# A change to a kernel

A Trainium2 kernel in raw Bass. Each change is traced through the code before it is run; then its result is given, and at the end why.

## The inputs

The reference program's inputs, by name, type and shape:

~~~text
x: float32 [4, 512, 256]
ctx_1024: float32 [4, 512, 256]
mask_1x1xSxS2_bf1: bool [1, 1, 512, 512]
mask_BxSxS2_ik1: int32 [4, 512, 512]
mask_BxS2_bf0: bool [4, 512]
L0_attn_w_q: float32 [16, 16, 16]
L0_attn_w_k: float32 [16, 16, 16]
L0_attn_w_v: float32 [16, 16, 16]
L0_xattn_Wv: float32 [16, 16]
L0_xattn_Wk: float32 [16, 16]
L0_xattn_Wq: float32 [16, 16]
L0_xattn_Wo: float32 [256, 256]
L0_xattn_bo: float32 [256]
L0_ffn_sim_matrix: float32 [256, 16]
L0_ffn_gates: float32 [16]
L0_ffn_q_proj: float32 [16, 256, 64]
L0_ffn_k_proj: float32 [16, 256, 64]
L0_ffn_v_proj: float32 [16, 256, 64]
L0_ffn_o_proj: float32 [16, 64, 256]
L1_attn_Wq: float32 [256, 256]
L1_attn_Wkv: float32 [512, 256]
L1_attn_Wo: float32 [256, 256]
L1_xattn_Wq: float32 [256, 256]
L1_xattn_bq: float32 [256]
L1_xattn_Wk: float32 [256, 256]
L1_xattn_bk: float32 [256]
L1_xattn_Wv: float32 [256, 256]
L1_xattn_bv: float32 [256]
L1_xattn_Wo: float32 [256, 256]
L1_xattn_bo: float32 [256]
L1_ffn_W_fc: float32 [1024, 256]
L1_ffn_ln_w: float32 [1024]
L1_ffn_ln_b: float32 [1024]
L1_ffn_W_proj: float32 [256, 1024]
L2_attn_Wqkv: float32 [256, 768]
L2_attn_bqkv: float32 [768]
L2_attn_gamma_q: float32 [256]
L2_attn_beta_q: float32 [256]
L2_attn_gamma_k: float32 [256]
L2_attn_beta_k: float32 [256]
L2_attn_Wo: float32 [256, 256]
L2_attn_bo: float32 [256]
L2_xattn_Wq: float32 [1024, 256]
L2_xattn_bq: float32 [1024]
L2_xattn_Wk: float32 [1024, 256]
L2_xattn_bk: float32 [1024]
L2_xattn_Wv: float32 [1024, 256]
L2_xattn_bv: float32 [1024]
L2_xattn_Wo: float32 [256, 1024]
L2_xattn_bo: float32 [256]
L2_ffn_rms_w: float32 [256]
L2_ffn_gate_w: float32 [8, 256]
L2_ffn_W1: float32 [8, 256, 1024]
L2_ffn_b1: float32 [8, 1024]
L2_ffn_W2: float32 [8, 1024, 256]
L2_ffn_b2: float32 [8, 256]
L3_attn_Wqkv: float32 [256, 768]
L3_attn_Wout: float32 [256, 256]
L3_attn_bout: float32 [256]
L3_xattn_W: float32 [256, 256]
L3_xattn_b: float32 [256]
L3_xattn_D: float32 [1, 256]
L3_ffn_hasher_w: float32 [32, 256]
L3_ffn_keys: float32 [64, 32]
L3_ffn_values_down: float32 [64, 256, 32]
L3_ffn_values_up: float32 [64, 32, 256]
L3_ffn_scale: float32 [1]
~~~

## The kernel

This version passes the check below. Parts that the changes do not touch are left out, as marked.

~~~python
from contextlib import ExitStack, contextmanager
import concourse.bass as bass
import numpy as np
from concourse import mybir
F32 = mybir.dt.float32
BF16 = mybir.dt.bfloat16
F32R = mybir.dt.float32r
I32 = mybir.dt.int32
U32 = mybir.dt.uint32
U8 = mybir.dt.uint8
ALU = mybir.AluOpType
ACT = mybir.ActivationFunctionType
AX = mybir.AxisListType
B, T, D, P = 4, 512, 256, 128
NT, NC = T // P, D // P
H, HD, PITCH = 16, D // 16, 32
GROUPS = H * PITCH // P
PAIRS = H // 2
# ... lines 19 to 23 left out
EXPERTS, HIDDEN_CHUNKS = 8, F // P
MIX, MIXD = 16, 64
SLOTS, SLOTD = 64, 32
BANK = 512
BANKS = 8
# ... lines 29 to 31 left out
MASKED = -1e30
SEMS = 36
WIDTHS = {
# ... lines 35 to 51 left out
CONSTS = [("ident", P), ("causal", BANK), ("gather", PITCH), ("scatter", GROUPS * P), ("guard8", 1), ("guard6", 1), ("ones_k", 1), ("iota", 64), ("ones", P), ("upto", P), ("blocks", P),
# ... lines 53 to 55 left out
TILES = B * T // P + EXPERTS - 1
# ... lines 57 to 59 left out
    for name, width in fields:
# ... lines 61 to 64 left out
    return sum(width for _, width in WIDTHS[name])
ARENAS = [max(*(pack_width(n) for n in SUBLAYERS[0::2]), pack_width("L2_ffn") + 2 * EXPERT),
          max(pack_width(n) for n in SUBLAYERS[1::2])]
class Net:
    def __init__(self, nc, ctx):
        self.nc, self.ctx = nc, ctx
        self.banks = [[ctx.enter_context(nc.semaphore(f"sem_{half}_{i}")) for i in range(SEMS)] for half in range(2)]
        self.turn = 0
        self.tensors = 0
        self.psum = ctx.enter_context(nc.psum_tensor("psum", [P, BANKS, BANK], F32))
    def keep_warm(self, pe, products, bank=BANKS - 1, after=None):
        if after is not None:
            pe.wait_ge(*after)
        for _ in range(products):
            pe.matmul(self.psum[:, bank, :], self.select[:, 0, :], self.select[:, 0:BANK // P, :], start=True, stop=True)
    def sbuf(self, name, shape, dt=F32, ctx=None):
        self.tensors += 1
        return (ctx or self.ctx).enter_context(self.nc.sbuf_tensor(f"{name}_{self.tensors}", shape, dt))
    @contextmanager
    def block(self):
        mine, other = self.banks[self.turn], self.banks[1 - self.turn]
        self.turn = 1 - self.turn
        free = iter(mine)
        with self.nc.Block() as block:
            @block.gpsimd
            def _(pool):
                pool.sem_clear(range(other[0].num, other[-1].num + 1))
            yield block, lambda signals: next(free)
class Product:
    def __init__(self, engine, rows, cols, mms, out, finish, split=None):
        self.engine, self.rows, self.cols, self.mms = engine, rows, cols, mms
        self.out, self.finish, self.split = out, finish, split
# ... lines 97 to 103 left out
    src = ps[0:p.rows, 0:p.cols]
    if p.split:
        src = src.rearrange("p (a b) -> p a b", a=p.split)
    kind, *args = p.finish
    if kind == "act":
        func, bias, scale = args
        kw = {} if bias is None else {"bias": bias}
        return eng.activation(p.out, src, func, scale=scale, **kw)
# ... lines 112 to 117 left out
        table, other_out, other_table = args
# ... lines 119 to 124 left out
    return eng.scalar_tensor_tensor(out=p.out, in0=src, scalar=scalar, in1=other, op0=op0, op1=op1)
COPY = ("act", ACT.Copy, None, 1.0)
VCOPY = ("copy",)
def products(net, table, start=None):
    owner = [p.engine for p in table]
    with net.block() as (block, sem):
        product_done, act_done, dve_done = sem("product"), sem("finished"), sem("finished")
        if start is not None:
            @block.sync
            def _(sp):
                fetch(start, sp)
            @block.gpsimd
            def _(pool):
                add_bias(start, pool)
# ... lines 139 to 153 left out
        def _(act):
            for n, p in enumerate(table):
                if p.engine == "act":
                    act.wait_ge(product_done, n + 1)
                    finished(act, p, net.psum[:, n % BANKS, :]).then_inc(act_done, 1)
# ... lines 159 to 168 left out
def cols_out(engine, w, width, src, m, out, finish=COPY, rows=P, n=T, bias=None):
# ... lines 170 to 172 left out
def rows_out(engine, src, t, w, width, at, n, out, finish=COPY, bias=None, split=None):
# ... lines 174 to 176 left out
        engine, finish = "dve", ("tensor", row.rearrange("p (a b) -> p a b", a=split) if split else row, ALU.add)
    return Product(engine, P, n, summed(terms), out, finish, split)
class Norm:
    def __init__(self, net, x, xn, xc, need, parts, whole, room):
        self.net, self.x, self.xn, self.xc, self.need, self.parts, self.whole, self.room = net, x, xn, xc, need, parts, whole, room
def open_norm(norm, sem, banks):
    norm.banks = banks
    norm.stats_done, norm.mv_done, norm.guarded = sem("stats"), sem("mean and variance"), sem("variance + eps")
    norm.rstd_done, norm.xn_done, norm.turned_done = sem("1/std of a tile"), sem("normalised tile"), sem("tile turned")
    norm.high_done = sem("turned tile copied, with its high part")
# ... lines 187 to 190 left out
def wait_weights(norm, sp):
    sp.wait_ge(*norm.need)
# ... lines 193 to 202 left out
    net = norm.net
# ... lines 204 to 227 left out
def roots(norm, pool):
    for t in range(NT):
        pool.wait_ge(norm.guarded, t + 1)
        pool.tensor_tensor(norm.net.rstd[:, t:t + 1], norm.net.rstd[:, t:t + 1], norm.net.minus_half[:, 0:1], ALU.pow)\
            .then_inc(norm.rstd_done, 1)
# ... lines 233 to 235 left out
        mm = pe.transpose(norm.net.psum[:, norm.banks[t], c * P:(c + 1) * P], norm.xn[:, t, c * P:(c + 1) * P], norm.net.ident)
    mm.then_inc(norm.turned_done, 1)
def turn_rest(norm, pe, first):
    for t in range(first, NT):
        norm.net.keep_warm(pe, WARM_TAIL, bank=norm.banks[NT - 1])
        turn_tile(norm, pe, t)
# ... lines 242 to 249 left out
class Start:
    def __init__(self, x, fetches=(), bias=None):
        self.x, self.fetches, self.bias = x, fetches, bias
def fetch(start, sp):
    for signal, to, source in start.fetches:
        sp.dma_start(to, source).then_inc(signal, 16)
def add_bias(start, pool, done=None):
    if start.bias is not None:
        ins = pool.tensor_tensor(start.x[:, :, :], start.x[:, :, :], start.bias.unsqueeze(1).broadcast_to([P, NT, D]), ALU.add)
        if done is not None:
            ins.then_inc(done, 1)
def layernorm(net, x, xn, xc, bias=None, fetches=()):
    with ExitStack() as ctx:
# ... lines 263 to 265 left out
        with net.block() as (block, sem):
            stats_done, mv_done, rstd_done = sem("stats"), sem("mean and variance"), sem("1/std")
            xn_done, turned_done, guarded = sem("normalised tile"), sem("transposed chunk"), sem("variance + eps")
            bias_done = sem("bias added to a tile")
# ... lines 270 to 274 left out
            def _(pool):
# ... lines 276 to 279 left out
                if bias is not None:
                    for t in range(NT):
                        pool.wait_ge(xn_done, t + 1)
                        if t:
                            pool.wait_ge(bias_done, t)
                        pool.tensor_tensor(x[:, t, :], x[:, t, :], bias, ALU.add).then_inc(bias_done, 1)
            @block.sync
            def _(sp):
                for signal, to, source in fetches:
                    sp.dma_start(to, source).then_inc(signal, 16)
            @block.vector
            def _(dve):
# ... lines 292 to 297 left out
                for t in range(NT):
                    dve.tensor_scalar(xn[:, t, :], x[:, t, :], mv[:, t, 0:1], rstd[:, t:t + 1],
                                      ALU.subtract, ALU.mult).then_inc(xn_done, 1)
# ... lines 301 to 303 left out
            def _(pe):
                net.keep_warm(pe, WARM_LAYERNORM)
                for t in range(NT):
                    pe.wait_ge(xn_done, t + 1)
                    for c in range(NC):
                        mm = pe.transpose(net.psum[:, t, c * P:(c + 1) * P], xn[:, t, c * P:(c + 1) * P], net.ident)
                    mm.then_inc(turned_done, 1)
            @block.scalar
            def _(act):
# ... lines 313 to 355 stand in the diff
                    if t >= 2:
# ... lines 357 to 398 stand in the diff
                for t in range(NT):
                    if t + 1 < NT:
                        copy(t + 1)
                    dve.wait_ge(probs_done, t + 1)
# ... lines 403 to 420 stand in the diff
    ring = (0, 1, 2)
    outputs = 2 * PAIRS
    halves = [slice(j * STACK, (j + 1) * STACK) for j in range(2)]
    if jobs is None:
        def jobs(j, c):
            return chunk_terms(*((W["wk"], ksrc) if j else (W["wq"], qsrc)), c), None
    table = [jobs(j, c) for c in range(NC) for j in range(2)]
# ... lines 428 to 436 left out
    with ExitStack() as ctx:
        sb = lambda name, shape, dt=F32: net.sbuf(name, shape, dt, ctx=ctx)
        qs, ks = sb("qs", [P, PAIRS, T], F32R), sb("ks", [P, PAIRS, T], F32R)
        v, o = sb("v", [P, NT, H, PITCH]), sb("o", [P, GROUPS, T])
        high, low = sb("high", [P, 4, T], F32R) if norm.room is None else norm.room, sb("low", [P, 4, T], F32R)
        nmax, spread = sb("nmax", [P, PAIRS, NT, 2]), sb("spread", [P, 2, NT, P])
        first_probs, second_probs = sb("probs_even", [P, NT, 2, T]), sb("probs_odd", [P, 2, 2, T])
        inverse, wide_inverse = sb("inverse", [P, 2, NT, 4]), sb("wide_inverse", [P, NT, 4, PITCH])
        value = first_probs[:, 0:2, :, :].rearrange("p a j n -> p (a j) n")
        rotated = o
        def probs(n):
            p, kt = divmod(n, steps)
            return second_probs[:, kt % 2, :, :] if p % 2 else first_probs[:, kt, :, :]
        with net.block() as (block, sem):
            product_done, value_done, high_done, low_done = sem("product"), sem("value"), sem("high"), sem("low")
            cos_done, sin_done, zeroed = sem("times cosine"), sem("times sine"), sem("zeroed")
            placed, stacked = sem("parts in place"), sem("stacked q or k copied")
            v_done, v_copied = sem("values product"), sem("values copied")
            cleared, scores_done = sem("spread zeroed"), sem("a tile's scores, both heads")
            row_read = sem("a turn's bank read: maximum taken, or -max put into q")
            split_high, split_done, turned_done = sem("high part of -max"), sem("low part of -max"), sem("-max transposed")
            colscores_done, probs_done = sem("transposed scores"), sem("exp")
# ... lines 459 to 462 left out
            bias_done, added = sem("bias added to x"), sem("output of a tile added to x")
            open_norm(norm, sem, (3, 4, 5, 6))
            @block.sync
            def _(sp):
                fetch(start, sp)
                wait_weights(norm, sp)
# ... lines 469 to 481 left out
            def _(pe):
                def stack(p):
                    for is_k in range(2):
                        m, src = 2 * p + is_k, 2 * (p // 4) + is_k
# ... lines 486 to 726 left out
            def _(sp):
                wait_weights(norm, sp)
            @block.gpsimd
            def _(pool):
                roots(norm, pool)
# ... lines 732 to 756 left out
            def _(act):
                copy_turned(norm, act)
# ... lines 759 to 769 left out
def add_output(net, x, terms, norm):
    with net.block() as (block, sem):
        out_done, added = sem("output of a tile"), sem("output of a tile added to x")
        open_norm(norm, sem, (4, 5, 6, 7))
        @block.sync
        def _(sp):
            wait_weights(norm, sp)
        @block.gpsimd
        def _(pool):
            roots(norm, pool)
        @block.tensor
        def _(pe):
            for t in range(NT):
                for i, (lhsT, rhs) in enumerate(terms[t]):
                    mm = pe.matmul(net.psum[:, t, 0:D], lhsT, rhs, start=i == 0, stop=i == len(terms[t]) - 1)
                mm.then_inc(out_done, 1)
            turn_rest(norm, pe, 0)
        @block.scalar
        def _(act):
            copy_turned(norm, act)
        @block.vector
        def _(dve):
            for t in range(NT):
                dve.wait_ge(out_done, t + 1)
                dve.tensor_tensor(x[:, t, :], x[:, t, :], net.psum[:, t, 0:D], ALU.add).then_inc(added, 1)
                behind_tile(norm, dve, t, added)
def alternate(n):
    return "dve" if n % 2 else "act"
def copied(engine):
    return COPY if engine == "act" else VCOPY
def chunk_terms(w, src, c):
    return summed([(w[:, i * D + c * P:i * D + (c + 1) * P], src[:, i, :]) for i in range(NC)])
def L0_attn(net, W, x, xn, xc, norm, start, **_):
    with ExitStack() as ctx:
        q = net.sbuf("q", [P, NC, T], ctx=ctx)
        k = net.sbuf("k", [P, NC, T], ctx=ctx)
# ... lines 806 to 834 stand in the diff
    jobs = [(t, j) for j in range(3) for t in range(NT)]
    half = MIXD // 2
    span = [(t + 1) * P for t in range(NT)]
    values_from = 2 * NT
    with ExitStack() as ctx:
        sb = lambda name, shape, dt=F32: net.sbuf(name, shape, dt, ctx=ctx)
# ... lines 841 to 844 left out
        sig, raw, logit = sb("sig", [P, MIX]), sb("raw", [P, NT, MIX]), sb("logit", [P, NT, MIX])
# ... lines 846 to 850 left out
        nmax, total, inverse = sb("nmax", [P, NT]), sb("total", [P, NT]), sb("inverse", [P, NT])
        gate_inverse, probs_t = sb("gate_inverse", [P, NT, MIX]), sb("probs_t", [P, 2, T])
        probs, scores = (W[j].rearrange("p (t n) -> p t n", t=NT) for j in "qk")
        mixed = weighed[:, :, :, :].rearrange("p i d e -> p i (d e)").rearrange("p i (e d) -> p i e d", d=MIXD)
        mixed_c = [W[j].rearrange("p (c n) -> p c n", n=T) for j in "kv"]
        with net.block() as (block, sem):
            step, colsum_done, sim_done, raw_done, exped, sig_done = (sem("step"), sem("column sums"), sem("similarity"),
                                                                      sem("products"), sem("exp"), sem("sigmoid"))
            floor_done, root_done = sem("sums of squares kept above zero"), sem("1/norms")
            high_done, low_done, values_low = sem("high part of a matrix"), sem("low part of q's or k's matrix"), sem("low part of v's matrix")
            product_done, weighed_done, summed_done = sem("products"), sem("weighed"), sem("summed")
            rows_turned, rows_copied = sem("q or k transposed"), sem("q or k copied")
            scores_done, max_done, probs_done = sem("scores"), sem("maximum"), sem("exp of a tile")
            turned_done, copied_done, out_done = sem("exp transposed"), sem("transpose copied"), sem("p @ v")
            mixed_done, mix_turned, mix_copied = sem("mixed"), sem("half a mixed tile transposed"), sem("half a mixed tile copied")
            product_out, added = sem("output of a tile"), sem("output of a tile added to x")
            open_norm(norm, sem, (0, 1, 2, 3))
            def slot(n):
                return n % 3 if n < values_from else (n - values_from) % 2
            def output(t):
                return net.psum[:, 4 + 2 * (t % 2), 0:D]
            @block.sync
            def _(sp):
                fetch(start, sp)
                wait_weights(norm, sp)
# ... lines 876 to 965 left out
                def project(t):
                    pe.wait_ge(mix_copied, 2 * t + 2)
                    for c in range(2 * NT):
                        mm = pe.matmul(output(t), mixed_c[c // 4][:, c % 4, t * P:(t + 1) * P], W["o"][:, c * D:(c + 1) * D],
                                       start=c == 0, stop=c == 2 * NT - 1)
                    mm.then_inc(product_out, 1)
# ... lines 972 to 1010 left out
            def _(dve):
# ... lines 1012 to 1089 left out
                dve.tensor_tensor(e[:, :, :], g[:, :, :], mx[:, :].unsqueeze(2).broadcast_to([P, NT, MIX]),
                                  ALU.subtract).then_inc(exped, 1)
# ... lines 1092 to 1098 left out
                for t in range(NT):
                    maximum(t)
# ... lines 1101 to 1114 left out
def L1_xattn(net, W, x, xn, xc, cc, norm, start, **_):
    with ExitStack() as ctx:
        q = net.sbuf("q", [P, NC, T], ctx=ctx)
        k = net.sbuf("k", [P, NC, T], ctx=ctx)
        v = net.sbuf("v", [P, NT, D], ctx=ctx)
        o = net.sbuf("o", [P, NC, D, 2], ctx=ctx)
# ... lines 1121 to 1135 stand in the diff
        gamma = net.sbuf("gamma", [P, 2], ctx=ctx)
        edge = net.sbuf("edge", [P, 2, 2], ctx=ctx)
        low = net.sbuf("low", [P, F * D // P], ctx=ctx)
        shift = net.sbuf("shift", [P, F // P, P], ctx=ctx)
        with net.block() as (block, sem):
            step, sum_done = sem("step"), sem("sum over partitions")
            shift_done, bias_done = sem("norm's offsets on every column"), sem("projected offsets")
            @block.tensor
            def _(pe):
# ... lines 1145 to 1150 left out
                mm.then_inc(bias_done, 1)
            @block.vector
            def _(dve):
# ... lines 1154 to 1159 left out
                for i, w in enumerate((W["fc"], W["proj"])):
# ... lines 1161 to 1165 left out
                for i, w in enumerate((W["fc"], W["proj"])):
                    then(dve.tensor_scalar(low[:, :], w, edge[:, 1, i:i + 1], None, ALU.is_lt))
                    then(dve.scalar_tensor_tensor(out=w, in0=w, scalar=edge[:, 0, i:i + 1], in1=low[:, :],
                                                  op0=ALU.is_gt, op1=ALU.subtract))
                dve.tensor_copy(shift[:, :, :], W["ln_b"].unsqueeze(2).broadcast_to([P, F // P, P])).then_inc(shift_done, 1)
                dve.wait_ge(bias_done, 1)
                dve.tensor_copy(W["bo"], net.psum[:, 1, 0:D])
def L1_ffn(net, W, x, xn, parts, norm, start, **_):
    chunks, early = F // P, 4
    with ExitStack() as ctx:
        sb = lambda name, shape, dt=F32: net.sbuf(name, shape, dt, ctx=ctx)
# ... lines 1177 to 1180 left out
        with net.block() as (block, sem):
# ... lines 1182 to 1185 left out
            bias_done, out_done, added = sem("bias added to x"), sem("output of a tile"), sem("output of a tile added to x")
# ... lines 1187 to 1189 left out
            def output(t):
                return net.psum[:, 4 + t // 2, t % 2 * D:(t % 2 + 1) * D]
            @block.sync
            def _(sp):
                fetch(start, sp)
                wait_weights(norm, sp)
            @block.gpsimd
            def _(pool):
                pool.tensor_copy(proj[:, 0:F], W["proj"][:, 0:F]).then_inc(proj_done, 1)
                add_bias(start, pool, bias_done)
                for t in range(NT):
                    pool.wait_ge(guarded, t + 1)
                    pool.tensor_tensor(rstd[:, t:t + 1], rstd[:, t:t + 1], net.minus_half[:, 0:1], ALU.pow).then_inc(rstd_done, 1)
                roots(norm, pool)
# ... lines 1204 to 1286 left out
        sb = lambda name, shape, dt=F32: net.sbuf(name, shape, dt, ctx=ctx)
# ... lines 1288 to 1290 left out
        std, inverse = sb("std", [P, NT, 2]), sb("inverse", [P, NT, 2])
        masked, k_rows, states = sb("masked", [P, 2, 4, T]), sb("k_rows", [P, NT - 1, T]), sb("states", [P, NT - 1, T])
# ... lines 1293 to 1298 left out
            def _(sp):
                fetch(start, sp)
# ... lines 1301 to 1464 left out
        nmax = net.sbuf("nmax", [P, ring], ctx=ctx)
        total = net.sbuf("total", [P, 2, 2, NT], ctx=ctx)
        inverse = net.sbuf("inverse", [P, 2, 2, NT], ctx=ctx)
# ... lines 1468 to 1601 left out
        sb = lambda name, shape, dt=F32: net.sbuf(name, shape, dt, ctx=ctx)
# ... lines 1603 to 1609 left out
            product_done, high_done, low_done = sem("product"), sem("high part"), sem("low part, or values: bank read")
# ... lines 1611 to 1613 left out
            def _(sp):
                fetch(start, sp)
            @block.gpsimd
            def _(pool):
                add_bias(start, pool)
# ... lines 1619 to 1636 left out
            def _(act):
                for n, (p, is_k) in enumerate(jobs):
                    act.wait_ge(product_done, n + 1)
                    act.activation((k if is_k else q)[0][:, p, :], net.psum[:, n % BANKS, :], ACT.Identity,
                                   bias=(W["bk"] if is_k else W["bq"])[:, p:p + 1]).then_inc(high_done, 1)
# ... lines 1642 to 1661 left out
        sb = lambda name, shape, dt=F32: net.sbuf(name, shape, dt, ctx=ctx)
# ... lines 1663 to 1669 left out
            def _(sp):
                fetch(start, sp)
                sp.wait_ge(rows_done, NT)
                sp.dma_start(xr_d[b].rearrange("(t p) d -> p t d", p=P), xr[:, :, :]).then_inc(net.routed, 16)
            @block.gpsimd
            def _(pool):
                pool.wait_ge(mean_done, 1)
                pool.tensor_tensor(ms[:, :], ms[:, :], net.minus_half[:, 0:NT], ALU.pow).then_inc(root_done, 1)
# ... lines 1678 to 1714 left out
            def _(act):
                act.wait_ge(shifted, 1)
                act.activation(e[:, :, :], e[:, :, :], ACT.Exp).then_inc(exped, 1)
            @block.sync
            def _(sp):
                sp.wait_ge(ready, 2)
                sp.dma_start(route_d[b], route[:, :, :]).then_inc(net.routed, 16)
                sp.wait_ge(net.routed, 32)
def place_tokens(net, pos, weight, tiles_of, one_hot, rms, gates_d, xr_d, xs_d):
    cols = B * NT
    with ExitStack() as ctx:
        sb = lambda name, shape, dt=F32: net.sbuf(name, shape, dt, ctx=ctx)
        rows, routes = sb("rows", [P, cols, D]), sb("routes", [P, B, 2, NT])
        hot, spot = sb("hot", [P, cols, EXPERTS]), sb("spot", [P, cols, EXPERTS])
        counts, tiles, ends, starts = (sb(name, [P, EXPERTS]) for name in ("counts", "tiles", "ends", "starts"))
        steps, over = sb("steps", [P, cols]), sb("over", [P, EXPERTS, cols])
# ... lines 1731 to 1733 left out
            rows_loaded, pos_done = sem("rows"), sem("positions")
            @block.sync
            def _(sp):
                sp.dma_start(routes[:, :, :, :], gates_d.rearrange("b p i t -> p b i t")).then_inc(loaded, 16)
                sp.dma_start(rows[:, :, :], xr_d.rearrange("b (t p) d -> p (b t) d", p=P)).then_inc(rows_loaded, 16)
# ... lines 1739 to 1787 left out
            def _(pool):
                pool.wait_ge(pos_done, 1)
                pool.wait_ge(rows_loaded, 16)
                for c in range(cols):
                    pool.indirect_dma_start(out=xs_d[:, :], out_offset=bass.IndirectOffsetOnAxis(ap=pos[:, c:c + 1], axis=0),
                                            in_=rows[:, c, :], in_offset=None).then_inc(net.scattered, 16)
                pool.wait_ge(net.scattered, 16 * cols)
def expert_tiles(net, rms, tiles_of, one_hot, up_w, down_w, w1, w2, bias_d, xs_d, ys_d):
    with ExitStack() as ctx:
        sb = lambda name, shape, dt=F32: net.sbuf(name, shape, dt, ctx=ctx)
        rows = sb("sorted_rows", [P, TILES, D])
        bias, bias_parts = sb("bias", [P, D]), sb("bias_parts", [P, D], F32R)
# ... lines 1800 to 1803 left out
        with net.block() as (block, sem):
# ... lines 1805 to 1890 left out
            def _(act):
                act.wait_ge(bias_loaded, 16)
                act.activation(bias_parts[:, :], bias[:, :], ACT.Copy).then_inc(high_done, 1)
                def silu(i, half):
# ... lines 1895 to 1897 left out
                    for f in range(4):
                        at = EXPERT // 2 + 4 * half + f
                        ins = act.activation(ht[:, i % 2, 4 * half + f, :], net.psum[:, 2 * (i % 2) + half, f * P:(f + 1) * P], ACT.Silu,
                                             bias=up_w[i % 2][:, at:at + 1])
# ... lines 1902 to 1915 left out
            def _(dve):
                dve.wait_ge(high_done, 1)
                dve.tensor_tensor(bias_parts[32:64, :], bias[32:64, :], bias_parts[32:64, :].bitcast(F32), ALU.subtract).then_inc(low_done, 1)
                def scale(i):
# ... lines 1920 to 1934 left out
def return_tokens(net, pos, weight, ys_d, x_mid, x_late, then_fetch):
    cols = B * NT
    with ExitStack() as ctx:
        mine, all_x = net.sbuf("expert_rows", [P, cols, D], ctx=ctx), net.sbuf("all_x", [P, cols, D], ctx=ctx)
        with net.block() as (block, sem):
            x_loaded, added, stored = sem("x"), sem("added to x"), sem("x stored")
            @block.gpsimd
            def _(pool):
                for c in range(cols):
                    pool.indirect_dma_start(out=mine[:, c, :], out_offset=None, in_=ys_d[:, :],
                                            in_offset=bass.IndirectOffsetOnAxis(ap=pos[:, c:c + 1], axis=0)).then_inc(net.fetched[c // NT], 16)
            @block.vector
            def _(dve):
                dve.wait_ge(x_loaded, 16)
                for c in range(cols):
                    if c % NT == 0:
                        dve.wait_ge(net.fetched[c // NT], 16 * NT)
                    dve.scalar_tensor_tensor(out=all_x[:, c, :], in0=mine[:, c, :], scalar=weight[:, c:c + 1], in1=all_x[:, c, :],
                                             op0=ALU.mult, op1=ALU.add).then_inc(added, 1)
            @block.sync
            def _(sp):
                sp.dma_start(all_x[:, :, :], x_mid.rearrange("b (t p) d -> p (b t) d", p=P)).then_inc(x_loaded, 16)
                for n in range(B):
                    sp.wait_ge(added, NT * (n + 1))
# ... lines 1959 to 1962 left out
                for signal, to, source in then_fetch:
                    sp.dma_start(to, source).then_inc(signal, 16)
def L3_attn(net, W, x, xn, xc, norm, start, **_):
    def jobs(j, c):
        w, wr = (W["wk"], W["wkr"]) if j else (W["wq"], W["wqr"])
        return chunk_terms(w, xc, c), chunk_terms(wr, xc, c)
    softmax_heads(net, W, x, xc, xc, HD ** -0.5, True, None, norm, start, jobs=jobs, rope=(W["cos"], W["sin"]))
def L3_xattn(net, W, x, xn, xc, ct, cc, kmask, b, norm, start, **_):
# ... lines 1971 to 1999 stand in the diff
        sb = lambda name, shape, dt=F32: net.sbuf(name, shape, dt, ctx=ctx)
        hc, sim = sb("hc", [SLOTD, T]), sb("sim", [P, NT, SLOTS])
        top, index, indexf = sb("top", [P, NT, 8]), sb("index", [P, NT, 8], U32), sb("indexf", [P, NT, 8])
# ... lines 2003 to 2005 left out
        with net.block() as (block, sem):
            hashed, hash_copied, sim_done, sim_copied = sem("hash"), sem("hash copied"), sem("similarity"), sem("similarity copied")
            step, shifted, exped, ready = sem("step"), sem("values - max"), sem("exp"), sem("gates")
            turned_done, gates_copied, split_done = sem("gates transposed"), sem("gates copied"), sem("the matrix that spreads the gates")
            down_done, silu_done, spread_done, weighed = sem("down product"), sem("silu"), sem("gates spread"), sem("weighed")
            normed_added, out_done = sem("normalised x added"), sem("output product")
            @block.sync
            def _(sp):
                fetch(start, sp)
            def output(t):
                return net.psum[:, 6 + t // 2, t % 2 * D:(t % 2 + 1) * D]
            @block.tensor
            def _(pe):
# ... lines 2019 to 2030 left out
                def up(n):
                    pe.wait_ge(weighed, n + 1)
                    for t in range(NT):
                        mm = pe.matmul(output(t), hidden[:, n, t * P:(t + 1) * P], W["up"][:, n * D:(n + 1) * D],
# ... lines 2035 to 2064 left out
            def _(pool):
                pool.tensor_copy(spread[:, :], W["spread"]).then_inc(split_done, 1)
                pool.tensor_tensor(x[:, :, :], x[:, :, :], xn[:, :, :], ALU.add).then_inc(normed_added, 1)
# ... lines 2068 to 2116 left out
                    dve.scalar_tensor_tensor(out=x[:, t, :], in0=output(t), scalar=W["scale"], in1=x[:, t, :], op0=ALU.mult, op1=ALU.add)
BODIES = dict(L0_attn=L0_attn, L0_xattn=L0_xattn, L0_ffn=L0_ffn, L1_attn=L1_attn, L1_xattn=L1_xattn, L1_ffn=L1_ffn,
              L2_attn=L2_attn, L2_xattn=L2_xattn, L2_ffn=L2_ffn, L3_attn=L3_attn, L3_xattn=L3_xattn, L3_ffn=L3_ffn)
def decoder(nc, x_d, ctx_d, mask_d, kmask_d, w1_d, w2_d, bias_d, earlier_d, consts_d, select_d, packs_d, ternary_d, kept_d, out_d,
            batches=B):
    with ExitStack() as ctx:
        net = Net(nc, ctx)
        spots, width = offsets(CONSTS)
        consts = net.sbuf("consts", [P, width])
        (net.ident, net.causal, net.gather, net.scatter, net.guard8, net.guard6, net.ones_k, net.iota, net.ones, net.upto, net.blocks, net.expert_rows, net.half, net.minus_half) = (consts[:, at:at + n] for at, n in spots.values())
        net.ones_pp = net.ones
        net.ident16 = net.sbuf("narrow", [P, P], BF16)[:, :]
        narrow_halves = net.sbuf("narrow_halves", [P, 3, 2, P], BF16)
        net.half_ident, net.half_causal, net.half_causal_cols = (narrow_halves[:, i, :, :] for i in range(3))
        arenas = [net.sbuf(f"arena{i}", [P, ARENAS[i]]) for i in range(2)]
        x, xn, xc = net.sbuf("x", [P, NT, D]), net.sbuf("xn", [P, NT, D]), net.sbuf("xc", [P, NC, T])
        ct, cc = net.sbuf("ct", [P, NT, D]), net.sbuf("cc", [P, NC, T])
        net.stats, net.mv, net.rstd = net.sbuf("stats", [P, NT, 6]), net.sbuf("mean_var", [P, NT, 2]), net.sbuf("rstd", [P, NT])
        net.select = net.sbuf("select", [P, 16, P], F32R)
        spots, width = offsets(WIDTHS["L1_ffn"])
# ... lines 2137 to 2145 left out
        loaded = [ctx.enter_context(nc.semaphore(f"weights_loaded_{i}")) for i in range(2)]
# ... lines 2147 to 2149 left out
        net.up_loaded = [ctx.enter_context(nc.semaphore(f"experts_up_loaded_{i}")) for i in range(2)]
        net.down_loaded = [ctx.enter_context(nc.semaphore(f"experts_down_loaded_{i}")) for i in range(2)]
        net.routed = ctx.enter_context(nc.semaphore("routed"))
        x_loaded, ctx_loaded = (ctx.enter_context(nc.semaphore(name)) for name in ("x_loaded", "context_loaded"))
        net.scattered = ctx.enter_context(nc.semaphore("rows_in_their_places"))
        net.fetched = [ctx.enter_context(nc.semaphore(f"experts_rows_back_{n}")) for n in range(B)]
# ... lines 2156 to 2166 left out
            def _(pool):
                pool.memset(zeros, 0.0).then_inc(cleared, 1)
# ... lines 2169 to 2183 left out
            def _(dve):
                dve.wait_ge(loaded_consts, 32)
                dve.tensor_copy(net.select[:, :, :], raw_select[:, 0:16, :])
                dve.tensor_copy(net.ident16, net.ident)
                dve.tensor_copy(narrow_halves[:, :, :, :].rearrange("p a i n -> p (a i) n"), raw_select[:, 16:, :])
# ... lines 2189 to 2204 left out
                def _(pe):
                    pe.wait_ge(ctx_loaded, 16)
                    for c in range(NC):
                        for t in range(NT):
                            mm = pe.transpose(net.psum[:, c, t * P:(t + 1) * P], ct[:, t, c * P:(c + 1) * P], net.ident)
                        mm.then_inc(turned_done, 1)
                @block.scalar
                def _(act):
                    for c in range(NC):
                        act.wait_ge(turned_done, c + 1)
                        act.activation(cc[:, c, :], net.psum[:, c, :], ACT.Copy)
                @block.vector
                def _(dve):
                    if output:
                        dve.tensor_copy(xn[:, :, :], x[:, :, :]).then_inc(out_ready, 1)
                        dve.wait_ge(out_ready, 1)
                    dve.wait_ge(x_loaded, 16)
                    dve.tensor_copy(x[:, :, :], x_next)
# ... lines 2223 to 2225 left out
                def _(pool):
                    pool.sem_clear(range(first_loaded.num, ctx_loaded.num + 1))
# ... lines 2228 to 2276 left out
                def _(sp):
                    sp.dma_start(net.earlier, earlier_d).then_inc(earlier_loaded, 16)
                    sp.dma_start(spot_of(late[0]), packs_d[late[0]]).then_inc(first_loaded, 16)
                    sp.wait_ge(earlier_loaded, 16)
# ... lines 2281 to 2435 left out
~~~

## The check

Each version is built for the chip and then run in the instruction-level simulator with its race detector on. The run must end, and the outputs must be finite and agree with the reference within bounds. A version can fail by a data race, a semaphore race, a deadlock, NaN or inf, wrong values, a read of memory that it has not written, or a refusal by the build. The simulator fills memory that was never written with NaN and refuses most reads of bytes that still belong to an earlier tile.

## Change 1, to the kernel above

~~~diff
--- before.py
+++ after.py
@@ -313,43 +313,76 @@
                 for t in range(NT - 1):
                     act.wait_ge(turned_done, t + 1)
                     act.activation(of_tile(xc, t), turned_tile(t), ACT.Copy)
-def wide_attention(net, q, k, values, width, causal, finish, keep=None, gone=None, norm=None):
-    masked = causal or keep is not None
-    score_banks = (0, 1, 6, 7)
+def x_of(norm, t):
+    return norm.x[:, t, :]
+class Settle:
+    def __init__(self, k, q, steps):
+        self.k, self.q, self.steps = k, q, steps
+class KeyMask:
+    def __init__(self, raw, gone, source):
+        self.raw, self.gone, self.source = raw, gone, source
+def wide_attention(net, table, start, q, k, values, width, causal, finish, scale, settle=None, mask=None, output=None, norm=None):
+    masked = causal or mask is not None
+    owner = [p.engine for p in table]
+    scored = len(q) + len(k)
+    span = [(t + 1) * P if causal else T for t in range(NT)]
     with ExitStack() as ctx:
         probs = net.sbuf("probs", [P, NT, T], ctx=ctx)
         scores = net.sbuf("scores", [P, NT, T], ctx=ctx) if masked else None
-        kept = net.sbuf("kept", [P, 2, T], ctx=ctx) if keep is not None else None
         probs_t = net.sbuf("probs_t", [P, 2, T], ctx=ctx)
-        nmax = net.sbuf("nmax", [P, NT], ctx=ctx)
-        total = net.sbuf("total", [P, NT], ctx=ctx)
-        inverse = net.sbuf("inverse", [P, NT], ctx=ctx)
-        span = [(t + 1) * P if causal else T for t in range(NT)]
+        nmax, total, inverse = (net.sbuf(name, [P, NT], ctx=ctx) for name in ("nmax", "total", "inverse"))
         with net.block() as (block, sem):
-            scores_done, kept_done, max_done, probs_done = sem("scores"), sem("kept"), sem("maximum"), sem("exp")
+            product_done, act_done, dve_done = sem("product"), sem("product finished by ScalarE"), sem("product finished by VectorE")
+            settled, other_settled, mask_ready = sem("k settled"), sem("q settled"), sem("mask")
+            scores_done, max_done, probs_done = sem("scores"), sem("maximum"), sem("exp")
             turned_done, copied_done, out_done = sem("transposed"), sem("transpose copied"), sem("p @ v")
             inverse_done, tile_done = sem("1/sum"), sem("tile written")
-            if norm is not None:
-                open_norm(norm, sem, score_banks)
-                @block.sync
-                def _(sp):
-                    wait_weights(norm, sp)
-                @block.gpsimd
-                def _(pool):
-                    roots(norm, pool)
+            bias_done, product_out, added = sem("bias added to x"), sem("output of a tile"), sem("output of a tile added to x")
+            loaded = sem("mask loaded")
+            open_norm(norm, sem, (4, 5, 6, 7) if output else (0, 1, 2, 3))
+            @block.sync
+            def _(sp):
+                if mask is not None:
+                    sp.dma_start(mask.raw, mask.source).then_inc(loaded, 16)
+                fetch(start, sp)
+                wait_weights(norm, sp)
+            @block.gpsimd
+            def _(pool):
+                if mask is not None:
+                    pool.wait_ge(loaded, 16)
+                    pool.tensor_scalar(mask.gone, mask.raw.bitcast(U8), 0, MASKED, ALU.not_equal, ALU.mult).then_inc(mask_ready, 1)
+                if settle is not None and settle.q is not None:
+                    pool.wait_ge(dve_done, owner[0:len(q)].count("dve"))
+                    settle.q(pool, other_settled)
+                add_bias(start, pool, bias_done)
+                roots(norm, pool)
             @block.tensor
             def _(pe):
+                def product(n):
+                    for where, lhsT, rhs, start, stop, turn in table[n].mms:
+                        mm = pe.matmul(net.psum[0:table[n].rows, n, 0:table[n].cols], lhsT, rhs, start=start, stop=stop)
+                    mm.then_inc(product_done, 1)
                 def score(t):
+                    if t == 0:
+                        pe.wait_ge(act_done, owner[0:scored].count("act"))
+                        pe.wait_ge(dve_done, owner[0:scored].count("dve"))
+                        if settle is not None:
+                            pe.wait_ge(settled, settle.steps)
+                            if settle.q is not None:
+                                pe.wait_ge(other_settled, settle.steps)
                     for i, (a, b) in enumerate(zip(q, k)):
-                        mm = pe.matmul(net.psum[:, score_banks[t], 0:span[t]], a[:, t * P:(t + 1) * P], b[:, 0:span[t]],
+                        mm = pe.matmul(net.psum[:, t, 0:span[t]], a[:, t * P:(t + 1) * P], b[:, 0:span[t]],
                                        start=i == 0, stop=i == len(q) - 1)
                     mm.then_inc(scores_done, 1)
                 def turn(t):
                     pe.wait_ge(probs_done, t + 1)
+                    if t == 0:
+                        pe.wait_ge(act_done, owner.count("act"))
+                        pe.wait_ge(dve_done, owner.count("dve"))
                     if t >= 2:
                         pe.wait_ge(copied_done, t - 1)
                     for c in range(span[t] // P):
-                        mm = pe.transpose(net.psum[:, 2 + t % 2, c * P:(c + 1) * P], probs[:, t, c * P:(c + 1) * P], net.ident)
+                        mm = pe.transpose(net.psum[:, 4 + t % 2, c * P:(c + 1) * P], probs[:, t, c * P:(c + 1) * P], net.ident)
                     mm.then_inc(turned_done, 1)
                 def weigh(t):
                     pe.wait_ge(copied_done, t + 1)
@@ -357,42 +390,57 @@
                         pe.wait_ge(tile_done, t - 1)
                     n = span[t] // P
                     for c in range(n):
-                        mm = pe.matmul(net.psum[:, 4 + t % 2, 0:width], probs_t[:, t % 2, c * P:(c + 1) * P],
+                        mm = pe.matmul(net.psum[:, 6 + t % 2, 0:width], probs_t[:, t % 2, c * P:(c + 1) * P],
                                        values(c), start=c == 0, stop=c == n - 1)
                     mm.then_inc(out_done, 1)
+                def project(c):
+                    src, w = output
+                    pe.wait_ge(tile_done, NT - 1 + c)
+                    for t in range(NT):
+                        mm = pe.matmul(net.psum[:, t, 0:D], src[:, c, t * P:(t + 1) * P], w[:, c * D:(c + 1) * D],
+                                       start=c == 0, stop=c == NC - 1)
+                        if c == NC - 1:
+                            mm.then_inc(product_out, 1)
+                for n in range(len(table)):
+                    product(n)
                 for t in range(NT):
                     score(t)
                 turn(0)
                 for t in range(NT):
                     if t + 1 < NT:
                         turn(t + 1)
+                    if t == NT - 1 and output:
+                        project(0)
                     weigh(t)
-                if norm is not None:
-                    turn_rest(norm, pe, 0)
+                if output:
+                    project(1)
+                turn_rest(norm, pe, 0)
             @block.vector
             def _(dve):
                 def maximum(t):
                     dve.wait_ge(scores_done, t + 1)
-                    src = net.psum[:, score_banks[t], 0:span[t]]
+                    src = net.psum[:, t, 0:span[t]]
                     if not masked:
                         dve.tensor_reduce(nmax[:, t:t + 1], src, AX.X, ALU.max, negate=True).then_inc(max_done, 1)
                         return
-                    if keep is not None:
-                        if t >= 2:
-                            dve.wait_ge(max_done, t - 1)
-                        dve.tensor_tensor(kept[:, t % 2, :], src, keep, ALU.mult).then_inc(kept_done, 1)
-                        dve.wait_ge(kept_done, t + 1)
-                        src, mask = kept[:, t % 2, :], gone
-                    else:
-                        mask = net.causal[:, BANK - span[t]:BANK]
-                    dve.tensor_tensor_reduce(scores[:, t, 0:span[t]], src, mask, -1.0, 3e38, ALU.add, ALU.min,
+                    if mask is not None and t == 0:
+                        dve.wait_ge(mask_ready, 1)
+                    cut = mask.gone if mask is not None else net.causal[:, BANK - span[t]:BANK]
+                    dve.tensor_tensor_reduce(scores[:, t, 0:span[t]], src, cut, -scale, 3e38, ALU.add, ALU.min,
                                              nmax[:, t:t + 1]).then_inc(max_done, 1)
                 def copy(t):
                     dve.wait_ge(turned_done, t + 1)
                     if t >= 2:
                         dve.wait_ge(out_done, t - 1)
-                    dve.tensor_copy(probs_t[:, t % 2, 0:span[t]], net.psum[:, 2 + t % 2, 0:span[t]])\
+                    dve.tensor_copy(probs_t[:, t % 2, 0:span[t]], net.psum[:, 4 + t % 2, 0:span[t]])\
                        .then_inc(copied_done, 1)
+                for n, p in enumerate(table):
+                    if n == scored and settle is not None:
+                        dve.wait_ge(dve_done, owner[0:scored].count("dve"))
+                        settle.k(dve, settled)
+                    if p.engine == "dve":
+                        dve.wait_ge(product_done, n + 1)
+                        finished(dve, p, net.psum[:, n, :]).then_inc(dve_done, 1)
                 for t in range(NT):
                     maximum(t)
                 copy(0)
@@ -403,18 +451,30 @@
                     dve.reciprocal(inverse[:, t:t + 1], total[:, t:t + 1]).then_inc(inverse_done, 1)
                     dve.wait_ge(inverse_done, t + 1)
                     dve.wait_ge(out_done, t + 1)
-                    finish(dve, t, net.psum[:, 4 + t % 2, 0:width], inverse[:, t:t + 1]).then_inc(tile_done, 1)
-                    if norm is not None:
+                    if t == 0 and start.bias is not None and not output:
+                        dve.wait_ge(bias_done, 1)
+                    finish(dve, t, net.psum[:, 6 + t % 2, 0:width], inverse[:, t:t + 1]).then_inc(tile_done, 1)
+                    if not output:
                         behind_tile(norm, dve, t, tile_done)
+                if output:
+                    if start.bias is not None:
+                        dve.wait_ge(bias_done, 1)
+                    for t in range(NT):
+                        dve.wait_ge(product_out, t + 1)
+                        dve.tensor_tensor(x_of(norm, t), x_of(norm, t), net.psum[:, t, 0:D], ALU.add).then_inc(added, 1)
+                        behind_tile(norm, dve, t, added)
             @block.scalar
             def _(act):
+                for n, p in enumerate(table):
+                    if p.engine == "act":
+                        act.wait_ge(product_done, n + 1)
+                        finished(act, p, net.psum[:, n, :]).then_inc(act_done, 1)
                 for t in range(NT):
                     act.wait_ge(max_done, t + 1)
-                    src = scores[:, t, 0:span[t]] if masked else net.psum[:, score_banks[t], 0:span[t]]
+                    src = scores[:, t, 0:span[t]] if masked else net.psum[:, t, 0:span[t]]
                     act.activation(probs[:, t, 0:span[t]], src, ACT.Exp, bias=nmax[:, t:t + 1],
                                    scale=-1.0 if masked else 1.0, accum_out=total[:, t:t + 1]).then_inc(probs_done, 1)
-                if norm is not None:
-                    copy_turned(norm, act)
+                copy_turned(norm, act)
 def softmax_heads(net, W, x, qsrc, ksrc, scale, causal, guard, norm, start, jobs=None, rope=None):
     lag, steps = 2, NT
     tiles = 2 * NT
@@ -806,29 +866,20 @@
         v = net.sbuf("v", [P, NT, D], ctx=ctx)
         tmp = net.sbuf("tmp", [P, 8, T], ctx=ctx)
         table = []
-        for i, (dst, w) in enumerate(((q, W["wq"]), (k, W["wk"]))):
+        for i, w in enumerate((W["wq"], W["wk"])):
             for c in range(NC):
                 at = 4 * i + 2 * c
                 table.append(cols_out("dve", w, D, xc, c * P, tmp[:, at, :], ("twice", W["cos"], tmp[:, at + 1, :], W["sin"])))
         table += [rows_out("act", xc, t, W["wv"], D, 0, D, v[:, t, :]) for t in range(NT)]
-        products(net, table, start)
-        with net.block() as (block, sem):
-            rotated = sem("rotated")
-            @block.vector
-            def _(dve):
-                for i, dst in enumerate((q, k)):
-                    a = tmp[:, 4 * i:4 * i + 4, :]
-                    dve.tensor_tensor(dst[:, 0, :], a[:, 0, :], a[:, 3, :], ALU.subtract).then_inc(rotated, 1)
-                    dve.tensor_tensor(dst[:, 1, :], a[:, 1, :], a[:, 2, :], ALU.add).then_inc(rotated, 1)
-            @block.scalar
-            def _(act):
-                act.wait_ge(rotated, 2)
-                act.activation(q[:, :, :], q[:, :, :], ACT.Copy, scale=D ** -0.5)
+        def rotate(eng, dst, a, done):
+            eng.tensor_tensor(dst[:, 0, :], a[:, 0, :], a[:, 3, :], ALU.subtract).then_inc(done, 1)
+            eng.tensor_tensor(dst[:, 1, :], a[:, 1, :], a[:, 2, :], ALU.add).then_inc(done, 1)
         def finish(dve, t, ps, inverse):
             return dve.scalar_tensor_tensor(out=x[:, t, :], in0=ps, scalar=inverse, in1=x[:, t, :],
                                             op0=ALU.mult, op1=ALU.add)
-        wide_attention(net, [q[:, c, :] for c in range(NC)], [k[:, c, :] for c in range(NC)],
-                       lambda c: v[:, c, :], D, True, finish, norm=norm)
+        settle = Settle(lambda dve, done: rotate(dve, k, tmp[:, 4:8, :], done), lambda pool, done: rotate(pool, q, tmp[:, 0:4, :], done), 2)
+        wide_attention(net, table, start, [q[:, c, :] for c in range(NC)], [k[:, c, :] for c in range(NC)],
+                       lambda c: v[:, c, :], D, True, finish, D ** -0.5, settle=settle, norm=norm)
 def L0_xattn(net, W, x, xn, xc, cc, norm, start, **_):
     softmax_heads(net, W, x, xc, cc, D ** -0.5, False, None, norm, start)
 def L0_ffn(net, W, x, xn, xc, parts, norm, start, **_):
@@ -1121,15 +1172,14 @@
         table = []
         for c in range(NC):
             table.append(cols_out("dve", W["wq"], D, xc, c * P, q[:, c, :], ("scalar", W["bq"][:, c:c + 1], D ** -0.5, ALU.add, ALU.mult)))
+        for c in range(NC):
             table.append(cols_out("act", W["wk"], D, cc, c * P, k[:, c, :], ("act", ACT.Identity, W["bk"][:, c:c + 1], 1.0)))
         table += [rows_out(alternate(t), cc, t, W["wv"], D, 0, D, v[:, t, :], copied(alternate(t)), W["bv"]) for t in range(NT)]
-        products(net, table, start)
         def finish(dve, t, ps, inverse):
             return dve.tensor_scalar(o[:, t % 2, :, t // 2], ps, inverse, None, ALU.mult)
-        wide_attention(net, [q[:, c, :] for c in range(NC)], [k[:, c, :] for c in range(NC)],
-                       lambda c: v[:, c, :], D, False, finish)
         src = o[:, :, :, :].rearrange("p c f r -> p c (f r)")
-        add_output(net, x, [[(src[:, c, t * P:(t + 1) * P], W["wo"][:, c * D:(c + 1) * D]) for c in range(NC)] for t in range(NT)], norm)
+        wide_attention(net, table, start, [q[:, c, :] for c in range(NC)], [k[:, c, :] for c in range(NC)],
+                       lambda c: v[:, c, :], D, False, finish, 1.0, output=(src, W["wo"]), norm=norm)
 def ternary(net, W):
     with ExitStack() as ctx:
         part = net.sbuf("part", [P, 2], ctx=ctx)
@@ -1971,29 +2021,21 @@
     with ExitStack() as ctx:
         sb = lambda name, shape, dt=F32: net.sbuf(name, shape, dt, ctx=ctx)
         q, k = sb("q", [P, NC, T]), sb("k", [P, NC, T])
-        raw, keep, gone = sb("raw", [P, T // 4], I32), sb("keep", [P, T]), sb("gone", [P, T])
+        raw, gone = sb("raw", [P, T // 4], I32), sb("gone", [P, T])
         table = []
         for c in range(NC):
             table.append(cols_out("act", W["w"], D, xc, c * P, q[:, c, :], ("act", ACT.Relu, W["b"][:, c:c + 1], 1.0)))
+        for c in range(NC):
             table.append(cols_out("dve", W["w"], D, cc, c * P, k[:, c, :], ("scalar", W["b"][:, c:c + 1], 0.0, ALU.add, ALU.max)))
-        products(net, table, start)
-        with net.block() as (block, sem):
-            loaded = sem("mask")
-            @block.sync
-            def _(sp):
-                sp.dma_start(raw[:, :], kmask[b].partition_broadcast(P)).then_inc(loaded, 16)
-            @block.vector
-            def _(dve):
-                for c in range(NC):
-                    dve.tensor_scalar(k[:, c, :], k[:, c, :], W["d"][:, c:c + 1], None, ALU.mult)
-                dve.wait_ge(loaded, 16)
-                dve.tensor_scalar(keep[:, :], raw[:, :].bitcast(U8), 0, None, ALU.is_equal)
-                dve.tensor_scalar(gone[:, :], raw[:, :].bitcast(U8), 0, MASKED, ALU.not_equal, ALU.mult)
+        def weigh_keys(dve, done):
+            for c in range(NC):
+                dve.tensor_scalar(k[:, c, :], k[:, c, :], W["d"][:, c:c + 1], None, ALU.mult).then_inc(done, 1)
         def finish(dve, t, ps, inverse):
             return dve.scalar_tensor_tensor(out=x[:, t, :], in0=ps, scalar=inverse, in1=x[:, t, :],
                                             op0=ALU.mult, op1=ALU.add)
-        wide_attention(net, [q[:, c, :] for c in range(NC)], [k[:, c, :] for c in range(NC)],
-                       lambda c: ct[:, c, :], D, False, finish, keep=keep[:, :], gone=gone[:, :], norm=norm)
+        wide_attention(net, table, start, [q[:, c, :] for c in range(NC)], [k[:, c, :] for c in range(NC)],
+                       lambda c: ct[:, c, :], D, False, finish, 1.0, settle=Settle(weigh_keys, None, NC),
+                       mask=KeyMask(raw[:, :], gone[:, :], kmask[b].partition_broadcast(P)), norm=norm)
 def L3_ffn(net, W, x, xn, xc, start, **_):
     chunks, depth, turn_at, exp_at = SLOTS * SLOTD // P, 4, 12, 3
     with ExitStack() as ctx:
~~~

### Trace

1. The diff in order.
 - `wide_attention` head: new parameters `table, start, scale, settle, mask, output`. `Settle`, `KeyMask` and `x_of` are new, and `kept` goes.
 - Semaphores: adds `product_done`, `act_done`, `dve_done`, `settled`, `other_settled`, `mask_ready`, `bias_done`, `product_out`, `added` and `loaded`. Norm banks become 4-7 or 0-3.
 - SP and Pool: mask DMA, `fetch`, mask build, `settle.q`, `add_bias` with `bias_done`.
 - PE: products in banks 0-7, scores in 0-3, transposes in 4/5, p @ v in 6/7, `project` in 0-3.
 - DVE: `maximum` without `kept`, a product loop holding `settle.k`, and the output add.
 - ACT: a product loop before the exps.
 - `L0_attn`: drops `products` and the rotation block; q rotates on Pool, k on DVE.
 - `L1_xattn`: table reordered, `add_output` replaced by `output=`.
 - `L3_xattn`: drops `products`, the mask block and `keep`; uses `Settle(weigh_keys, None, NC)`.

2. Semaphore count. Fixed names: 3+3+3+3+2+3+1 = 18. `open_norm` prints seven, with a few more lines left out. `SEMS = 36` leaves eleven for those lines. The pool does not look exhausted.

3. Banks in `L0_attn`. The table has four DVE products (n = 0..3) and four ACT products (n = 4..7), so `net.psum[..., n, ...]` uses banks 0..7 once each. Does score(0) overwrite an unread product in bank 0? `pe.wait_ge(dve_done, owner[0:scored].count("dve"))` waits for 4, after all of banks 0-3 are read; the ACT count there is 0. Transposes go to 4/5 and p @ v to 6/7. `turn(0)` waits for `act_done` 4 and `dve_done` 4 before either starts. Those waits also cover the writes of `v` that `weigh` reads.

4. Rotation in `L0_attn`. Pool waits for `dve_done` 2, so products 0 and 1 have filled `tmp[:, 0:4, :]`, which is what its lambda reads. DVE reaches n = 4, equal to `scored`, waits for `dve_done` 4, and rotates `tmp[:, 4:8, :]` into k. Each `rotate` increments twice, and `Settle(..., 2)` matches both PE waits. Pool's operands are all SBUF, which the Trainium skill's GPSIMD page requires, as that engine has no PSUM access. The inner part of the "twice" finish is left out.

5. Scale. q is no longer multiplied by `D ** -0.5`; instead scores become (s + causal) * -scale with a min reduction into `nmax`. The exp then takes -1.0 * scores + nmax, which equals scale*(s + causal) minus its maximum. The masked value of about -1e30/16 still exponentiates to 0. This is equivalent.

6. x and its bias. Could `finish` on tile 0 read x before Pool has added the bias? `if t == 0 and start.bias is not None and not output: dve.wait_ge(bias_done, 1)` orders it where a bias is given. `add_bias` attaches `bias_done` to its single instruction, so 1 is the right count.

7. `L1_xattn`. q products 0, 1 are on DVE and k products 2, 3 on ACT, so score(0) waits for `act_done` 2 and `dve_done` 2. Each engine takes its table entries in order of n, so those counts mean the first entries. Owners of the v entries come from `p.engine`, whatever `rows_out` chose, so totals agree with increments.

8. `project` in `L1_xattn`. Tile t is written to `o[:, t % 2, :, t // 2]`, so chunk 0 holds tiles 0 and 2, chunk 1 tiles 1 and 3. `project(0)` waits for `tile_done` 3 and `project(1)` for 4: both counts are enough. Can PE stop at `project(0)` while DVE waits on it? tile_done 3 needs copy(3), fed by turn(3), and out_done 3 from weigh(2); both are issued in trip t = 2. No cycle. Banks 0-3 are free, since turn(3) waited for `probs_done` 4. Each bank holds one accumulation group between the two calls, and weigh(3) uses bank 7, so the bits of banks 0-3 are not cleared.

9. Tail of norm. `turn_rest` warms `norm.banks[3]`: bank 3 without output, bank 7 with it. Without output, bank 3's scores were consumed before `probs_done` 4. With output, bank 7 is last read by finish(3), and `project(1)` waits for `tile_done` 4 before `turn_rest`. Both close.

10. `L3_xattn` mask. SP loads `mask.raw` and increments `loaded` by 16; Pool waits for 16, writes `gone`, and increments `mask_ready`. DVE waits for 1 before its first `maximum`. `s + -1e30` absorbs s in fp32, so dropping `keep` gives the same masked result.

11. `L3_xattn` settle. Its table is two ACT products for q (n = 0, 1) and two DVE products for k (n = 2, 3). There are no value products, because values come from `lambda c: ct[:, c, :]`. So `len(table)` is 4, and `scored = len(q) + len(k)` is 2 + 2 = 4. The DVE loop is `for n, p in enumerate(table): if n == scored and settle is not None:`. Does n ever equal 4? The trips are n = 0 (skipped, ACT), n = 1 (skipped), n = 2 (product, `dve_done` 1), n = 3 (product, `dve_done` 2), then the loop ends. `settle.k(dve, settled)` is never emitted. In `L0_attn` the table has 8 entries, so n = 4 exists there.

12. Consequence. PE in score(0): `act_done` 2 is met, `dve_done` 2 is met, then `pe.wait_ge(settled, settle.steps)` with steps = NC = 2. Is there another increment of `settled`? Its only use as a signal is the argument of `settle.k`; `settle.q` is None and would use `other_settled`. The value stays 0. PE never issues a score, DVE waits for `scores_done` 1 in maximum(0), ACT waits for `max_done` 1, and Pool in `roots` waits on the norm. Nothing releases them. The table is built wholly in printed lines, so no omitted line supplies a fifth entry.

13. Weighing. Steps 3 to 10 close, apart from omitted inner lines. Steps 11 and 12 give a wait no instruction can satisfy, on every schedule, in the `L3_xattn` block. The stuck wait on PE comes before any score is computed. The forecast is a hang at `settled >= 2`.

Verdict before the run: it deadlocks (chance of passing: 3 in 100).

### Result

The version was refused by the build.

~~~text
AssertionError: tensor_scalar on nc.gpsimd: op0=not_equal and op1=mult must each be one of bypass, add, subtract, mult, max, min, is_equal, is_gt, is_ge, is_le, is_lt, the Pool engine's TENSOR_SCALAR op set (neuron-cc: NCC_IXCG966 "Instruction engine check failed (Pool)"; a bit-vector op pair is a Vector-engine-only form there, NCC_IBIR766). not_equal and the bit-vector ops run on nc.vector.tensor_scalar; divide, pow, mod and abs_max on neither engine's tensor_scalar
  line 2296, in run_layers: BODIES[name](net, W, x=x, xn=xn, xc=xc, ct=ct, cc=cc, raw_mask=raw_mask, mask_loaded=mask_loaded, room=room, spot=spot,
  line 2036, in L3_xattn: wide_attention(net, table, start, [q[:, c, :] for c in range(NC)], [k[:, c, :] for c in range(NC)],
  line 349, in wide_attention: @block.gpsimd
  line 353, in _: pool.tensor_scalar(mask.gone, mask.raw.bitcast(U8), 0, MASKED, ALU.not_equal, ALU.mult).then_inc(mask_ready, 1)
~~~

## Trying a fix

The build stops in `L3_xattn`, at line 353 of `wide_attention`: `pool.tensor_scalar(..., ALU.not_equal, ALU.mult)`. The message lists the ops that Pool's `tensor_scalar` takes, and `not_equal` is missing; `mult` is present. The change moved this mask instruction from VectorE, where the op was legal, to Pool. A repair that keeps this `tensor_scalar` on Pool has to supply the same 0/1 value from a listed op. The bytes are read as `U8`, so none is negative and `is_gt` 0 equals `not_equal` 0; Pool keeps the work. The other printed Pool `tensor_scalar` calls: none. Behind this refusal stands the hang of steps 11 and 12: four entries never reach `n == scored` with `scored` 4. That loop needs one trip past the table, so `settle.k` is emitted there too.

~~~diff
--- before.py
+++ after.py
@@ -351,5 +351,5 @@
                 if mask is not None:
                     pool.wait_ge(loaded, 16)
-                    pool.tensor_scalar(mask.gone, mask.raw.bitcast(U8), 0, MASKED, ALU.not_equal, ALU.mult).then_inc(mask_ready, 1)
+                    pool.tensor_scalar(mask.gone, mask.raw.bitcast(U8), 0, MASKED, ALU.is_gt, ALU.mult).then_inc(mask_ready, 1)
                 if settle is not None and settle.q is not None:
                     pool.wait_ge(dve_done, owner[0:len(q)].count("dve"))
@@ -435,9 +435,9 @@
                     dve.tensor_copy(probs_t[:, t % 2, 0:span[t]], net.psum[:, 4 + t % 2, 0:span[t]])\
                        .then_inc(copied_done, 1)
-                for n, p in enumerate(table):
+                for n, p in enumerate(table + [None]):
                     if n == scored and settle is not None:
                         dve.wait_ge(dve_done, owner[0:scored].count("dve"))
                         settle.k(dve, settled)
-                    if p.engine == "dve":
+                    if p is not None and p.engine == "dve":
                         dve.wait_ge(product_done, n + 1)
                         finished(dve, p, net.psum[:, n, :]).then_inc(dve_done, 1)
~~~

Both ops are now in the printed set, and every nonzero byte still gives `MASKED`. In `L3_xattn` the extra trip has n = 4: VectorE waits for `dve_done` 2, weighs both chunks of k and brings `settled` to 2, as PE expects. In `L0_attn` the settling stays at n = 4, and the trip at n = 8 does nothing. The risk left is a race or a shortage of semaphores in parts not printed, which the refusal hid. Chance of passing: 80 in 100.

The patched version passed the check.

The run confirms that the build accepts `is_gt` with `mult` and that the whole check passes, though the patched version was not run on a chip. The patch cures both faults: Pool keeps the mask build and VectorE the weighing of k. No run tested the `table + [None]` hunk alone; that it was needed rests on the trace. Emitting `settle.k` outside the loop, between two ranges of products, would also serve.

## Why change 1 failed

The rule that decides the case comes from the message: each ALU op of a Pool `tensor_scalar` must belong to the set that Pool's form accepts, whatever the operands and waits. Before the change the same op pair was issued on VectorE, which takes it.

The second fault has its own rule: a wait for a count needs instructions that are emitted to reach it, and a hook at `n == scored` is emitted only if the loop reaches that n. No run showed that hang, because the build stopped first.

On a chip. The build refuses this version, so no program exists and nothing reaches a chip.

The trace in hindsight. Step 10 went wrong. It says "Pool waits for 16, writes `gone`, and increments `mask_ready`", checking only order and arithmetic and assuming that the instruction could be built on Pool. Seeing the op pair leave `@block.vector` for `@block.gpsimd` needs only the diff; the answer needs the op set, which the message supplies.

Steps 11 and 12 hold in the code. The patched version no longer has that fault, since its loop makes one trip past the table. Step 13 carries the error of step 10 on where it says that steps 3 to 10 close, and it ranked the hang first without placing a refusal by the build ahead of it.

Step 2 leaves eleven semaphores for the unseen lines, 36 - 18 - 7, which is right.

To carry over. When an elementwise instruction moves from VectorE to Pool, check each of its ALU ops against the set Pool's form accepts, not only its memories and waits. A hook placed inside a loop at `n == scored` also needs a table longer than `scored`, or a trip past its end.
